# Gated graph attention block followed by two softmax graph attention layers

A Trainium2 kernel in raw Bass, and a series of changes to it. Each change is traced through the code, then its result is given.

The 3327 nodes are padded to 26 tiles of 128, handled as 13 pairs, and most float32 operands of the products are split into high and low parts (ACT writes the high part of most of the computed ones, DVE or GpSimd the low). A first pass normalises each pair into HN, transposes it on PE and fills SLB, G, RA and SR. A second pass walks 13 pairs of 13 units: GpSimd adds scores into a ring of AF slots, DVE applies the leaky slope and the mask, ACT exponentiates, PE accumulates in PSUM, and gates then form the new X. Two further layers, in a loop over LAYERS, do attention with a row maximum over 7 chunks per tile. Counting semaphores alone order the engines, and many of them start from LEAD = 14 so that the first waits on a ring slot pass.

## The inputs

The reference program's inputs, by name, type and shape:

~~~text
x: float32 [3327, 256]
adj: float32 [3327, 3327]
L0_gnn_W_sa: float32 [256, 256]
L0_gnn_a_sa: float32 [1, 512]
L0_gnn_W_gcnb: float32 [256, 256]
L0_gnn_b_gcnb: float32 [256]
L0_gnn_Wa: float32 [1, 512]
L0_gnn_ba: float32 [1]
L0_gnn_Wb: float32 [1, 512]
L0_gnn_bb: float32 [1]
L1_gnn_W_stack: float32 [2, 256, 512]
~~~

## The kernel

This version passes the check below. Parts that the changes do not touch are left out, as marked.

~~~python
from contextlib import ExitStack
import concourse.bass as bass
from concourse import mybir
F32 = mybir.dt.float32
F32R = mybir.dt.float32r
U8 = mybir.dt.uint8
ALU = mybir.AluOpType
ACT = mybir.ActivationFunctionType
AX = mybir.AxisListType.X
P = 128
N = 3327
T = (N + P - 1) // P
NP = T * P
D = 256
K = D // P
PAIRS = T // 2
LAYERS = 2
SLOPE = 0.01
EPS_LN = 1e-5
EPS_DEN = 1e-5
GX = D + 2
HX = D + 4
WC = GX + HX + 2
X_PARTS = [(0, 8), (8, 16), (16, 22), (22, T)]
UNITS = T // 2
PART_J = [(0, 16), (16, T)]
C = 512
CHUNKS = (N + C - 1) // C
WIDTH = [C] * (CHUNKS - 1) + [NP - C * (CHUNKS - 1)]
REAL = [C] * (CHUNKS - 1) + [N - C * (CHUNKS - 1)]
BODY = 2 * CHUNKS
WHT_STORES = ((PAIRS + 1) // 2, PAIRS // 2)
BACK = [(0, 7), (7, PAIRS), (PAIRS, PAIRS + 7), (PAIRS + 7, T)]
LEAD = 14
def ring(slots, last=()):
    def build(steps):
        whole = (steps - len(last)) if last else steps
        return [i % slots for i in range(whole)] + list(last)
    return build
def before(slots, i):
    n = len(slots)
    j = i - 1
    while slots[j % n] != slots[i]:
        j -= 1
    return j
STAGE = ring(6, [3])(UNITS)
WORK1 = ring(5)(UNITS)
HALF1 = ring(3, [1])(UNITS)
SBANK = ring(5)(BODY)
TBANK = ring(2)(BODY)
WORK2 = ring(5)(BODY)
HALF2 = ring(3)(BODY)
ORDER = "S0 W5 T0 S1 W6 T1 S2 S3 T2 W0 S4 T3 W1 S5 T4 W2 S6 T5 W3 T6 W4".split()
EVACUATE = {0: (1,), 1: (2, 3), 2: (4,), 3: (5,), 4: (6,)}
def two_graph_blocks(nc, xt, adjt, wx, rows, wst, out):
    ctx = ExitStack()
    with ctx:
        def sb(name, shape, dt):
            return ctx.enter_context(nc.sbuf_tensor(name, shape, dt))
        def sem(name):
            return ctx.enter_context(nc.semaphore(name))
        adj8_d = nc.dram_tensor("adj8_scratch", [PAIRS, P, T, 2 * P], U8).ap()
        whT_d = nc.dram_tensor("whT_scratch", [T, P, 2 * K * P], F32).ap()
        x1_d = nc.dram_tensor("x1_scratch", [T, P, D], F32).ap()
        X = sb("X", [P, T, D], F32)
        RA = sb("RA", [P, T, 516], F32R)
        RB = sb("RB", [P, T * 516], F32R)
        G = RB[:, :].rearrange("p (t c) -> p t c", t=T)
        WsT = RB[:, 0:2 * K * NP].rearrange("p (s k n) -> p s k n", s=2, k=K)
        ROW = sb("ROW", [P, 2, NP], F32)
        SLB = ROW[:, 0, :]
        STG = ROW[:, 1, 0:6 * C].rearrange("p (s c) -> p s c", s=6)
        WRAW0 = ROW[:, 1, 0:2 * WC].rearrange("p (k c) -> p k c", k=K)
        AROW = ROW[:, 1, 2 * WC:2 * WC + 2 * D]
        WRAW1 = ROW[:, 0, 0:K * 2 * D].rearrange("p (k c) -> p k c", k=K)
        AF = sb("AF", [P, 5, C], F32)
        HN = AF[:, 0, :].rearrange("p (h c) -> p h c", h=2)
        FR = sb("FR", [P, 9, C], F32R)
        AH, AL, RR = 0, 3, 6
        HT = [FR[:, 2 * b:2 * b + 2, :].rearrange("p s (k n) -> p s k n", k=K) for b in range(2)]
        WHS = [FR[:, 4 + 2 * b:6 + 2 * b, :].rearrange("p h (s d n) -> p h s d n", s=2, d=K) for b in range(2)]
        WSL = FR[:, 8, :].rearrange("p (s k c) -> p s k c", s=2, k=K)
        A8 = sb("A8", [P, T, 2 * P], U8)
        WX = sb("WX", [P, 2, K, WC], F32R)
        PEB = sb("PEB", [P, 2, GX], F32)
        PAB = sb("PAB", [P, 2, GX], F32)
        BIAS = sb("BIAS", [P, GX], F32)
        IDN = sb("IDN", [P, P], F32)
        MV = sb("MV", [P, T, 2], F32)
        BN = sb("BN", [P, 2, 6], F32)
        LNT = sb("LNT", [P, 6, T], F32)
        RSTD, NMR = LNT[:, 4, :], LNT[:, 5, :]
        XA = sb("XA", [P, T, 2], F32)
        SR = sb("SR", [P, T], F32)
        COL = sb("COL", [P, 48], F32)
        WV = COL[:, 0:4].rearrange("p (s k) -> p s k", s=2)
        ZZ = COL[:, 4:8].rearrange("p (h c) -> p h c", h=2)
        SG = COL[:, 8:12].rearrange("p (h c) -> p h c", h=2)
        DN = COL[:, 12:14]
        CA = COL[:, 14:16]
        MX = COL[:, 16:16 + CHUNKS]
        SM = COL[:, 24:40].rearrange("p (h c) -> p h c", h=2)
        NMX = COL[:, 40:42]
        DEN = COL[:, 42:43]
        RIN = COL[:, 43:44]
        AG = COL[:, 44:48].rearrange("p (h c) -> p h c", h=2)
        PS = ctx.enter_context(nc.psum_tensor("PS", [P, 8, C], F32))
# ... lines 108 to 125 left out
        hthi_done = sem("hthi_done")
        htlo_done = sem("htlo_done")
        sl_mm = sem("sl_mm")
        g_mm = sem("g_mm")
        h2_mm = sem("h2_mm")
        slb_done = sem("slb_done")
        ghi_done = sem("ghi_done")
        glo_done = sem("glo_done")
        h2hi_done = sem("h2hi_done")
        h2lo_done = sem("h2lo_done")
        stage_full = [sem(f"stage_full{i}") for i in range(6)]
        s_done = sem("s_done")
        bytes_out = [sem(f"bytes_out{i}") for i in range(6)]
        lr_done = sem("lr_done")
        e_done = sem("e_done")
        masked = sem("masked")
        adjr_done = sem("adjr_done")
        hi_done = sem("hi_done")
        lo_done = sem("lo_done")
        mm_done = sem("mm_done")
        first_done = sem("first_done")
        e_copied = sem("e_copied")
        a_copied = sem("a_copied")
        post1 = sem("post1")
        z_ready = sem("z_ready")
        sg_ready = sem("sg_ready")
        v_ready = sem("v_ready")
        th_ready = sem("th_ready")
        x1_ready = sem("x1_ready")
        x1_stored = sem("x1_stored")
        x_ready = sem("x_ready")
        w1_in = sem("w1_in")
        w1_hi = sem("w1_hi")
        w1_ready = sem("w1_ready")
        hn1_done = sem("hn1_done")
        tp1_done = sem("tp1_done")
        hthi1_done = sem("hthi1_done")
        htlo1_done = sem("htlo1_done")
        ws_mm = sem("ws_mm")
        wt_mm = sem("wt_mm")
        wh_mm = sem("wh_mm")
        wshi_done = sem("wshi_done")
        wslo_done = sem("wslo_done")
        wthi_done = sem("wthi_done")
        wtlo_done = sem("wtlo_done")
        whhi_done = sem("whhi_done")
        whlo_done = sem("whlo_done")
        whT_stored = [sem(f"whT_stored{b}") for b in range(2)]
# ... lines 174 to 196 left out
        def staged(pr, u):
            return pr * (16 * stage_uses[STAGE[u]]) + 16 * (STAGE[:u].count(STAGE[u]) + 1)
        @block.sync
        def _(sp):
# ... lines 201 to 208 left out
            def load_unit(pr, u, first):
                b, n = before(STAGE, u), STAGE[:u].count(STAGE[u])
                if not (first and n == 0):
                    read = sp.to_reg(pr * UNITS + (LEAD + b + 1))
                    stored = sp.to_reg(pr * (16 * stage_uses[STAGE[u]]) + 16 * n)
# ... lines 214 to 220 left out
            for u in range(UNITS):
                load_unit(0, u, True)
            with sp.Fori(1, PAIRS) as pr:
                for u in range(UNITS):
                    load_unit(pr, u, False)
# ... lines 226 to 228 left out
            def store_whT(layer, pr, b):
                reached = sp.to_reg(layer * PAIRS + pr + (1 + LEAD))
                sp.wait_ge(w_ready, 2)
                sp.wait_ge(wtlo_done, reached)
                sp.dma_start(whT_d[bass.ds(2 * pr, 2), :, :].rearrange("t p f -> p t f"),
                             FR[:, 4 + 2 * b:6 + 2 * b, :].bitcast(F32)).then_inc(whT_stored[b], 16)
            with sp.Fori(0, LAYERS) as layer:
                reached = sp.to_reg(layer * (PAIRS * BODY) + (LEAD - CHUNKS))
                sp.wait_ge(w_ready, 2)
                sp.wait_ge(t_done, reached)
                sp.dma_start(WRAW1, wst[bass.ds(layer, 1), :, :, :].rearrange("o p k c -> p (o k) c"))\
                  .then_inc(w1_in, 16)
                with sp.Fori(0, (PAIRS - 1) // 2) as half:
                    for j in range(2):
                        store_whT(layer, half * 2 + j, j)
                store_whT(layer, PAIRS - 1, 0)
                for b in range(2):
                    reached = sp.to_reg(layer * (16 * WHT_STORES[b]) + (16 * WHT_STORES[b] + 16))
                    sp.wait_ge(w_ready, 2)
                    sp.wait_ge(whT_stored[b], reached)
                with sp.Fori(0, PAIRS) as pr:
                    for h in range(2):
                        reached = sp.to_reg(layer * (PAIRS * BODY) + pr * BODY + (LEAD + CHUNKS * (h - 1)))
# ... lines 252 to 267 left out
                sp.wait_ge(t_done, LEAD + LAYERS * PAIRS * BODY - BODY + chunks)
                sp.dma_start(back[:, t0:t1, :], x1_d[t0:t1, :, :].rearrange("t p d -> p t d"))\
                  .then_inc(x1_back[i], 16)
            full = T - 1
            for i, (t0, t1) in enumerate(BACK):
                t1 = min(t1, full)
                sp.wait_ge((early_out, late_out)[i // 2], i % 2 + 1)
                sp.dma_start(out[t0 * P:t1 * P, :].rearrange("(t p) d -> p t d", p=P), X[:, t0:t1, :])\
                  .then_inc(out_stored, 16)
            sp.dma_start(out[full * P:N, :], X[0:N - full * P, full, :]).then_inc(out_stored, 16)
            sp.wait_ge(out_stored, 16 * len(BACK) + 16)
            sp.wait_ge(x1_stored, 16 * PAIRS)
        @block.gpsimd
        def _(pool):
            pool.sem_inc(alo_done, LEAD)
            nc.gpsimd.memset(IDN[:, :], 0.0).then_inc(ident0, 1)
            nc.gpsimd.memset(RA[:, :, D:D + 1].bitcast(F32), 1.0).then_inc(ones_set, 1)
            nc.gpsimd.memset(RA[:, :, D + 1:D + 2].bitcast(F32), 0.0).then_inc(ones_set, 1)
            pool.wait_ge(ident0, 1)
            nc.gpsimd.affine_select(out=IDN[:, :], in_=IDN[:, :], compare_op=ALU.not_equal, fill=1.0,
                                    base=0, pattern=[[-1, P]], channel_multiplier=1).then_inc(ident, 1)
            pool.wait_ge(slb_done, PAIRS + LEAD)
            pool.wait_ge(h2lo_done, T + LEAD)
            pool.wait_ge(htlo_done, PAIRS)
            with pool.Fori(0, PAIRS) as pr:
                for u in range(UNITS):
                    s = WORK1[u]
                    reached = pool.to_reg(pr * UNITS + (LEAD + before(WORK1, u) + 1))
                    pool.wait_ge(ident, 1)
                    pool.wait_ge(lo_done, reached)
                    nc.gpsimd.tensor_tensor(
                        AF[:, s, :].rearrange("p (j i) -> p j i", j=2),
                        SLB[:, bass.ds(pr * 256, 256)].unsqueeze(1).broadcast_to([P, 2, 256]),
                        SR[:, 2 * u:2 * u + 2].unsqueeze(2).broadcast_to([P, 2, 256]),
                        ALU.add).then_inc(s_done, 1)
                    landed = pool.to_reg(staged(pr, u))
                    pool.wait_ge(ident, 1)
                    pool.wait_ge(stage_full[STAGE[u]], landed)
                    pool.wait_ge(ident, 1)
                    pool.dma_start(adj8_d[bass.ds(pr, 1), :, 2 * u:2 * u + 2, :].rearrange("o p j i -> p (o j i)"),
                                   STG[:, STAGE[u], :]).then_inc(bytes_out[STAGE[u]], 16)
            pool.wait_ge(lo_done, PAIRS * UNITS + LEAD)
            with pool.Fori(0, LAYERS) as layer:
                with pool.Fori(0, PAIRS) as pr:
                    pool.wait_ge(x_ready, layer * T + pr * 2 + 2)
                    pool.wait_ge(tp1_done, layer * PAIRS + pr + LEAD)
                    reached = pool.to_reg(layer * (PAIRS * BODY) + LEAD)
                    pool.wait_ge(ident, 1)
                    pool.wait_ge(av_done, reached)
                    nc.gpsimd.tensor_copy(HN, X[:, bass.ds(2 * pr, 2), :]).then_inc(hn1_done, 1)
                with pool.Fori(0, PAIRS) as pr:
                    for c in range(BODY):
                        w = WIDTH[c % CHUNKS]
                        pool.wait_ge(ahi_done, layer * (PAIRS * BODY) + pr * BODY + (c + 1))
                        nc.gpsimd.tensor_tensor(FR[:, AL + HALF2[c], 0:w], AF[:, WORK2[c], 0:w],
                                                FR[:, AH + HALF2[c], 0:w].bitcast(F32), ALU.subtract)\
                          .then_inc(alo_done, 1)
            back = ROW[:, :, :].rearrange("p h (t d) -> p (h t) d", d=D)
            for i, (t0, t1) in enumerate(BACK[:2]):
                pool.wait_ge(x_ready, LAYERS * T + t1)
                pool.wait_ge(x1_back[i], 16)
                nc.gpsimd.tensor_tensor(X[:, t0:t1, :], X[:, t0:t1, :], back[:, t0:t1, :], ALU.add)\
                  .then_inc(early_out, 1)
        @block.scalar
        def _(act):
            for s in (slb_done, adjr_done, e_copied):
                act.sem_inc(s, LEAD)
            act.wait_ge(ln_in, 1)
            nc.scalar.activation(LNT[:, 1, :], LNT[:, 0, :], ACT.Sqrt).then_inc(ln_sqrt, 1)
            def normalise(pr):
                act.wait_ge(tp_done, pr + LEAD)
                for h in range(2):
                    last = nc.scalar.activation(HN[:, h, :], X[:, bass.ds(2 * pr + h, 1), :].squeeze(1),
                                                ACT.Relu, scale=RSTD[:, bass.ds(2 * pr + h, 1)],
                                                bias=NMR[:, bass.ds(2 * pr + h, 1)])
                last.then_inc(hn_done, 1)
            def transposed_high(pr, b):
                act.wait_ge(tp_done, pr + 1 + LEAD)
                if not isinstance(pr, int):
                    act.wait_ge(h2_mm, pr * 2 - 2 + LEAD)
                nc.scalar.activation(HT[b][:, 0, :, :], PS[:, 4, :].rearrange("p (k n) -> p k n", k=K),
                                     ACT.Copy).then_inc(hthi_done, 1)
            def outputs_high(pr):
                act.wait_ge(sl_mm, pr + 1)
                nc.scalar.activation(SLB[:, bass.ds(pr * 256, 256)], PS[:, 5, 0:256], ACT.Copy)\
                  .then_inc(slb_done, 1)
                for h in range(2):
                    act.wait_ge(g_mm, pr * 2 + (h + 1))
                    nc.scalar.activation(G[:, bass.ds(2 * pr + h, 1), 0:GX].squeeze(1),
                                         PS[:, h, 0:GX], ACT.Copy).then_inc(ghi_done, 1)
                for h in range(2):
                    act.wait_ge(h2_mm, pr * 2 + (h + 1) + LEAD)
                    nc.scalar.activation(RA[:, bass.ds(2 * pr + h, 1), 0:D].squeeze(1),
                                         PS[:, 2 + h, 0:D], ACT.Copy).then_inc(h2hi_done, 1)
            act.wait_ge(ln_done, 1)
            normalise(0)
            transposed_high(0, 0)
            with act.Fori(0, (PAIRS - 1) // 2) as half:
                p2 = half * 2
                for j in range(2):
                    normalise(p2 + (j + 1))
                    transposed_high(p2 + (j + 1), (j + 1) % 2)
                    outputs_high(p2 + j)
            outputs_high(PAIRS - 1)
            def exp1(pr, u):
                q, i = u // UNITS, u % UNITS
                s = AF[:, WORK1[i], :]
                act.wait_ge(lr_done, pr * UNITS + (u + 1))
                nc.scalar.activation(s, s, ACT.Exp, scale=-1.0).then_inc(e_done, 1)
            def high1(pr, u):
                q, i = u // UNITS, u % UNITS
                free = LEAD + q * UNITS + before(HALF1, i) + 1
                act.wait_ge(mm_done, pr * UNITS + free)
                act.wait_ge(stage_full[STAGE[i]], staged(pr + q, i))
                nc.scalar.activation(FR[:, RR + HALF1[i], :], STG[:, STAGE[i], :], ACT.Copy)\
                  .then_inc(adjr_done, 1)
                act.wait_ge(masked, pr * UNITS + (LEAD + u + 1))
                nc.scalar.activation(FR[:, AH + HALF1[i], :], AF[:, WORK1[i], :], ACT.Copy).then_inc(hi_done, 1)
            def post_copy(pr):
                for h in range(2):
                    if h == 0:
                        act.wait_ge(first_done, pr + 1)
                    else:
                        act.wait_ge(mm_done, pr * UNITS + (LEAD + UNITS))
                    nc.scalar.activation(PEB[:, h, :], PS[:, h, 0:GX], ACT.Copy).then_inc(e_copied, 1)
            def post_gates(pr):
                act.wait_ge(z_ready, pr + 1)
                nc.scalar.activation(SG, ZZ, ACT.Tanh, scale=0.5).then_inc(sg_ready, 1)
            def post_sigmoid(pr):
                act.wait_ge(v_ready, pr + 1)
                nc.scalar.activation(PEB[:, :, 0:D], PEB[:, :, 0:D], ACT.Tanh, scale=0.5).then_inc(th_ready, 1)
            def post_store(pr):
                act.wait_ge(x1_ready, pr + 1)
                act.dma_start(x1_d[bass.ds(2 * pr, 2), :, :].rearrange("t p d -> p t d"),
                              X[:, bass.ds(2 * pr, 2), :]).then_inc(x1_stored, 16)
            def roots(n, t0, t1):
                act.wait_ge(ln_in, n + 1)
                nc.scalar.activation(LNT[:, 1, t0:t1], LNT[:, 0, t0:t1], ACT.Sqrt).then_inc(ln_sqrt, 1)
            def normalise2(pr):
                for t in (2 * pr, 2 * pr + 1):
                    nc.scalar.activation(X[:, t, :], X[:, t, :], ACT.Relu, scale=RSTD[:, t:t + 1],
                                         bias=NMR[:, t:t + 1]).then_inc(x_ready, 1)
            def units_act(pr, post, more, final=False):
                for u in range(UNITS):
                    if u + 2 < UNITS or more:
                        exp1(pr, u + 2)
                    if u + 1 < UNITS or more:
                        high1(pr, u + 1)
                    if post and u == 0:
                        post_copy(pr - 1)
                    if post and u == 1:
                        post_gates(pr - 1)
                    if post and u == 3:
                        post_sigmoid(pr - 1)
                    if post and u == 6:
                        post_store(pr - 1)
                    if final and u == 6:
                        roots(1, 0, T - 2)
                    if final and u == 8:
                        act.wait_ge(ln_done, 2)
                        act.wait_ge(x1_stored, 16 * (PAIRS - 1))
                    if final and u >= 8:
                        normalise2(u - 8)
            exp1(0, 0)
            exp1(0, 1)
            high1(0, 0)
            units_act(0, False, True)
            with act.Fori(1, PAIRS - 1) as pr:
                units_act(pr, True, True)
            units_act(PAIRS - 1, True, False, True)
# ... lines 438 to 451 left out
            def transposed_high2(base, pr, b):
                act.wait_ge(tp1_done, base + (pr + 1) + LEAD)
                if not isinstance(pr, int):
                    act.wait_ge(wh_mm, base + (pr - 1) + LEAD)
                nc.scalar.activation(HT[b][:, 0, :, :], PS[:, 7, :].rearrange("p (k n) -> p k n", k=K),
                                     ACT.Copy).then_inc(hthi1_done, 1)
# ... lines 458 to 471 left out
            def exps(tile, h, parts):
                if parts[0] == 0:
                    act.wait_ge(max_done, tile + 1)
                for c in parts:
                    r = ROW[:, h, c * C:c * C + REAL[c]]
                    nc.scalar.activation(r, r, ACT.Exp, bias=NMX[:, h:h + 1], accum_out=SM[:, h, c:c + 1])\
                      .then_inc(p_done, 1)
            def high2(chunks, c):
                w, s = WIDTH[c % CHUNKS], HALF2[c]
                act.wait_ge(m_done, chunks + (LEAD + c + 1))
                act.wait_ge(av_done, chunks + (LEAD + before(HALF2, c) + 1))
                nc.scalar.activation(FR[:, AH + s, 0:w], AF[:, WORK2[c], 0:w], ACT.Copy).then_inc(ahi_done, 1)
            def right_part(chunks, tile, h):
                act.wait_ge(av_done, chunks + (LEAD + CHUNKS * (h + 1)))
                act.wait_ge(rin_done, tile + (h + 1))
                nc.scalar.activation(PEB[:, h % 2, 0:D], PS[:, 7, D:2 * D], ACT.Copy, scale=RIN)\
                  .then_inc(right_done, 1)
            def steps_act(chunks, tile, first, last):
                for h in range(2):
                    for k in range(CHUNKS):
                        high2(chunks, h * CHUNKS + k)
                        if k == 0 and not (first and h == 0):
                            right_part(chunks, tile, h - 1)
                        if k >= CHUNKS - 3 and not (last and h == 1):
                            exps(tile + (h + 1), 1 - h, ((0, 1), (2, 3), (4, 5, 6))[k - (CHUNKS - 3)])
            with act.Fori(0, LAYERS) as layer:
                base = layer * PAIRS
                act.wait_ge(av_done, layer * (PAIRS * BODY) + LEAD)
                transposed_high2(base, 0, 0)
                with act.Fori(0, (PAIRS - 1) // 2) as half:
                    p2 = half * 2
                    for j in range(2):
                        transposed_high2(base, p2 + (j + 1), (j + 1) % 2)
                        outputs_high2(base, layer, p2 + j, j)
                outputs_high2(base, layer, PAIRS - 1, 0)
                chunks0, tile0 = layer * (PAIRS * BODY), layer * T
# ... lines 508 to 514 left out
        def _(dve):
# ... lines 516 to 537 left out
            nc.vector.tensor_tensor(WX[:, 1, :, :], WRAW0, WX[:, 0, :, :].bitcast(F32), ALU.subtract)\
              .then_inc(w_ready, 1)
            def statistics(pr, count):
                for h in range(2):
                    last = nc.vector.bn_stats(BN[:, h, :], X[:, bass.ds(2 * pr + h, 1), :].squeeze(1))
                last.then_inc(stat, 1)
                reached = dve.to_reg(count + 1)
                dve.wait_ge(w_ready, 2)
                dve.wait_ge(stat, reached)
                for h in range(2):
                    last = nc.vector.bn_aggr(AG[:, h, :], BN[:, h, :])
                last.then_inc(stat2, 1)
                dve.wait_ge(stat2, count + 1)
                nc.vector.tensor_copy(MV[:, bass.ds(2 * pr, 2), :], AG).then_inc(stat3, 1)
                reached = dve.to_reg(count + 1)
                dve.wait_ge(w_ready, 2)
                dve.wait_ge(stat3, reached)
            def aggregate(i):
                dve.wait_ge(stat0, min(2 * i + 2, 2 * len(X_PARTS) - 1) if i else 2)
                for t in range(*X_PARTS[i]):
                    last = nc.vector.bn_aggr(MV[:, t, :], bn0[:, t, :])
                last.then_inc(stat0, 1)
            def variances(n, t0, t1):
                nc.vector.tensor_scalar(LNT[:, 0, t0:t1], MV[:, t0:t1, 1], EPS_LN, None, ALU.add)\
                  .then_inc(ln_in, 1)
            def scales(n, t0, t1):
                v, sq, r, t, rstd, nmr = (LNT[:, i, t0:t1] for i in range(6))
                step = n * 6
                dve.wait_ge(ln_sqrt, n + 1)
                nc.vector.reciprocal(r, sq).then_inc(ln_step, 1)
                dve.wait_ge(ln_step, step + 1)
                nc.vector.tensor_tensor(t, v, r, ALU.mult).then_inc(ln_step, 1)
                dve.wait_ge(ln_step, step + 2)
                nc.vector.tensor_tensor(t, t, sq, ALU.add).then_inc(ln_step, 1)
                dve.wait_ge(ln_step, step + 3)
                nc.vector.tensor_scalar(t, t, 0.5, None, ALU.mult).then_inc(ln_step, 1)
                dve.wait_ge(ln_step, step + 4)
                nc.vector.reciprocal(rstd, t).then_inc(ln_step, 1)
                dve.wait_ge(ln_step, step + 5)
                nc.vector.tensor_tensor(nmr, MV[:, t0:t1, 0], rstd, ALU.mult).then_inc(ln_step, 1)
                dve.wait_ge(ln_step, step + 6)
                nc.vector.tensor_scalar(nmr, nmr, -1.0, None, ALU.mult).then_inc(ln_done, 1)
# ... lines 580 to 591 left out
            def transposed_low(pr, b):
                dve.wait_ge(hthi_done, pr + 1)
                nc.vector.tensor_tensor(HT[b][:, 1, :, :], PS[:, 4, :].rearrange("p (k n) -> p k n", k=K),
                                        HT[b][:, 0, :, :].bitcast(F32), ALU.subtract).then_inc(htlo_done, 1)
            def outputs_low(pr):
                for h in range(2):
                    g = G[:, bass.ds(2 * pr + h, 1), :].squeeze(1)
                    dve.wait_ge(ghi_done, pr * 2 + (h + 1))
                    nc.vector.tensor_tensor(g[:, GX:2 * GX], PS[:, h, 0:GX], g[:, 0:GX].bitcast(F32),
                                            ALU.subtract).then_inc(glo_done, 1)
                for h in range(2):
                    ra = RA[:, bass.ds(2 * pr + h, 1), :].squeeze(1)
                    dve.wait_ge(h2hi_done, pr * 2 + (h + 1))
                    nc.vector.tensor_copy(XA[:, bass.ds(2 * pr + h, 1), :].squeeze(1), PS[:, 2 + h, D:D + 2])
                    nc.vector.tensor_copy(SR[:, bass.ds(2 * pr + h, 1)], PS[:, 2 + h, D + 2:D + 3])
                    nc.vector.tensor_tensor(ra[:, GX:GX + D], PS[:, 2 + h, 0:D], ra[:, 0:D].bitcast(F32),
                                            ALU.subtract).then_inc(h2lo_done, 1)
            transposed_low(0, 0)
            with dve.Fori(0, (PAIRS - 1) // 2) as half:
                p2 = half * 2
                for j in range(2):
                    transposed_low(p2 + (j + 1), (j + 1) % 2)
                    outputs_low(p2 + j)
            outputs_low(PAIRS - 1)
            def leaky1(pr, u):
                s = AF[:, WORK1[u % UNITS], :]
                dve.wait_ge(s_done, pr * UNITS + (u + 1))
                nc.vector.scalar_tensor_tensor(s, s, SLOPE, s, ALU.mult, ALU.max).then_inc(lr_done, 1)
            def mask1(pr, u):
                q, i = u // UNITS, u % UNITS
                s = AF[:, WORK1[i], :]
                dve.wait_ge(e_done, pr * UNITS + (u + 1))
                dve.wait_ge(stage_full[STAGE[i]], staged(pr + q, i))
                nc.vector.tensor_tensor(s, s, STG[:, STAGE[i], :], ALU.mult).then_inc(masked, 1)
            def low1(pr, u):
                dve.wait_ge(hi_done, pr * UNITS + (u + 1))
                nc.vector.tensor_tensor(FR[:, AL + HALF1[u], :], AF[:, WORK1[u], :],
                                        FR[:, AH + HALF1[u], :].bitcast(F32), ALU.subtract).then_inc(lo_done, 1)
            def post_bias(pr):
                for h in range(2):
                    if h == 0:
                        dve.wait_ge(first_done, pr + 1)
                    else:
                        dve.wait_ge(mm_done, pr * UNITS + (LEAD + UNITS))
                    nc.vector.tensor_tensor(PAB[:, h, :], PS[:, 2 + h, 0:GX], BIAS[:, :], ALU.add)\
                      .then_inc(a_copied, 1)
                dve.wait_ge(a_copied, pr * 2 + (LEAD + 2))
                dve.wait_ge(e_copied, pr * 2 + (LEAD + 2))
                nc.vector.tensor_tensor(ZZ, PAB[:, :, D:GX], XA[:, bass.ds(2 * pr, 2), :], ALU.add)\
                  .then_inc(z_ready, 1)
                nc.vector.tensor_scalar(DN, PEB[:, :, D], EPS_DEN, None, ALU.add).then_inc(post1, 1)
            def post_mix(pr):
                dve.wait_ge(post1, pr * 6 + 1)
                nc.vector.reciprocal(DN, DN).then_inc(post1, 1)
                dve.wait_ge(sg_ready, pr + 1)
                nc.vector.tensor_scalar(SG, SG, 0.5, 0.5, ALU.mult, ALU.add).then_inc(post1, 1)
                dve.wait_ge(post1, pr * 6 + 3)
                nc.vector.tensor_tensor(CA, SG[:, :, 0], DN, ALU.mult).then_inc(post1, 1)
                for h in range(2):
                    last = nc.vector.tensor_scalar(PAB[:, h, 0:D], PAB[:, h, 0:D], SG[:, h, 1:2], None, ALU.mult)
                last.then_inc(post1, 1)
                dve.wait_ge(post1, pr * 6 + 5)
                for h in range(2):
                    last = nc.vector.scalar_tensor_tensor(PEB[:, h, 0:D], PEB[:, h, 0:D], CA[:, h:h + 1],
                                                          PAB[:, h, 0:D], ALU.mult, ALU.add)
                last.then_inc(v_ready, 1)
            def post_x1(pr):
                x = X[:, bass.ds(2 * pr, 2), :]
                dve.wait_ge(th_ready, pr + 1)
                nc.vector.scalar_tensor_tensor(x, PEB[:, :, 0:D], 0.5, x, ALU.mult, ALU.add).then_inc(post1, 1)
                dve.wait_ge(post1, pr * 6 + 6)
                nc.vector.tensor_scalar(x, x, 0.5, None, ALU.add).then_inc(x1_ready, 1)
                reached = dve.to_reg(pr + 1)
                dve.wait_ge(w_ready, 2)
                dve.wait_ge(x1_ready, reached)
                statistics(pr, pr)
            def units_dve(pr, post, more, final=False):
                for u in range(UNITS):
                    if u + 2 < UNITS or more:
                        leaky1(pr, u + 2)
                    if u + 1 < UNITS or more:
                        mask1(pr, u + 1)
                    low1(pr, u)
                    if post and u == 0:
                        post_bias(pr - 1)
                    if post and u == 2:
                        post_mix(pr - 1)
                    if post and u == 4:
                        post_x1(pr - 1)
                    if final and u == 5:
                        variances(1, 0, T - 2)
                    if final and u == 7:
                        scales(1, 0, T - 2)
            leaky1(0, 0)
            leaky1(0, 1)
            mask1(0, 0)
            units_dve(0, False, True)
            with dve.Fori(1, PAIRS - 1) as pr:
                units_dve(pr, True, True)
            units_dve(PAIRS - 1, True, False, True)
            post_bias(PAIRS - 1)
            post_mix(PAIRS - 1)
            post_x1(PAIRS - 1)
            variances(2, T - 2, T)
            scales(2, T - 2, T)
            nc.vector.memset(ROW[:, :, N:NP], 0.0).then_inc(pad_zero, 1)
            def transposed_low2(base, pr, b):
                dve.wait_ge(hthi1_done, base + (pr + 1))
                nc.vector.tensor_tensor(HT[b][:, 1, :, :], PS[:, 7, :].rearrange("p (k n) -> p k n", k=K),
                                        HT[b][:, 0, :, :].bitcast(F32), ALU.subtract).then_inc(htlo1_done, 1)
            def outputs_low2(base, pr, b):
                dve.wait_ge(wshi_done, base + (pr + 1))
                nc.vector.tensor_tensor(WsT[:, 1, :, bass.ds(pr * 256, 256)],
                                        PS[:, 0, :].rearrange("p (k n) -> p k n", k=K),
                                        WsT[:, 0, :, bass.ds(pr * 256, 256)].bitcast(F32), ALU.subtract)\
                  .then_inc(wslo_done, 1)
                dve.wait_ge(wthi_done, base + (pr + 1))
# ... lines 709 to 718 left out
            def evacuate(chunks, tile, c):
                h, k = c // CHUNKS, c % CHUNKS
                if k == 0:
                    dve.wait_ge(t_done, chunks + (LEAD + (h - 1) * CHUNKS))
                dve.wait_ge(sc_done, chunks + (LEAD + c + 1))
                nc.vector.tensor_scalar(ROW[:, h % 2, k * C:k * C + REAL[k]], PS[:, SBANK[c % BODY], 0:REAL[k]],
                                        1.0, None, ALU.mult, ALU.max, accum_out=MX[:, k:k + 1])\
                  .then_inc(ev_done, 1)
            def maximum(chunks, tile, h):
                dve.wait_ge(ev_done, chunks + (LEAD + (h + 1) * CHUNKS))
                nc.vector.reduce_max(NMX[:, h % 2:h % 2 + 1], MX, AX, negate=True).then_inc(max_done, 1)
                reached = dve.to_reg(tile + (h + 1))
                dve.wait_ge(w_ready, 2)
                dve.wait_ge(max_done, reached)
            def mask2(chunks, tile, c):
                h, k = c // CHUNKS, c % CHUNKS
                w = WIDTH[k]
                dve.wait_ge(t_done, chunks + (LEAD + c + 1))
                if h == 0 and k * (C // P) in (PART_J[0][0], PART_J[1][0]):
                    dve.wait_ge(adj8_full[int(k > 0)], (tile + 2) * 8)
                dve.wait_ge(alo_done, chunks + (LEAD + before(WORK2, c) + 1))
                j0, j1 = k * (C // P), k * (C // P) + w // P
# ... lines 741 to 743 left out
            def row_sum(chunks, tile, h):
                dve.wait_ge(p_done, chunks + (h + 1) * CHUNKS)
                nc.vector.reduce_sum(DEN, SM[:, h % 2, 0:CHUNKS], AX).then_inc(sum_step, 1)
                dve.wait_ge(sum_step, tile + (h + 1))
                nc.vector.reciprocal(RIN, DEN).then_inc(rin_done, 1)
            def sums_out(tile, h):
                dve.wait_ge(right_done, tile + (h + 1))
                nc.vector.scalar_tensor_tensor(PAB[:, h % 2, 0:D], PS[:, 7, 0:D], RIN, PEB[:, h % 2, 0:D],
                                               ALU.mult, ALU.add).then_inc(o_read, 1)
            def residual(tile, h, x):
                dve.wait_ge(o_read, tile + (h + 1) + LEAD)
                nc.vector.tensor_tensor(PAB[:, h % 2, 0:D], PAB[:, h % 2, 0:D], x, ALU.add).then_inc(res_done, 1)
                dve.wait_ge(res_done, tile + (h + 1))
                nc.vector.scalar_tensor_tensor(x, PAB[:, h % 2, 0:D], SLOPE, PAB[:, h % 2, 0:D], ALU.mult, ALU.max)\
                  .then_inc(x_ready, 1)
            def steps_dve(chunks, tile, pr, first, last):
                for h in range(2):
                    scores = not (last and h == 1)
                    post = not (first and h == 0)
                    nxt = (h + 1) * CHUNKS
                    for k in range(CHUNKS):
                        if scores and k == 0:
                            evacuate(chunks, tile, nxt)
                        if post and k == 0:
                            row_sum(chunks, tile, h - 1)
                        mask2(chunks, tile, h * CHUNKS + k)
                        if scores and k in EVACUATE:
                            for n in EVACUATE[k]:
                                evacuate(chunks, tile, nxt + n)
                        if post and k == 0:
                            sums_out(tile, h - 1)
                        if post and k == 1:
                            residual(tile, h - 1, X[:, bass.ds(2 * pr + (h - 1), 1), :].squeeze(1))
                        if scores and k == CHUNKS - 3:
                            maximum(chunks, tile, h + 1)
            with dve.Fori(0, LAYERS) as layer:
                base = layer * PAIRS
                dve.wait_ge(w1_in, layer * 16 + 16)
# ... lines 782 to 785 left out
                transposed_low2(base, 0, 0)
                with dve.Fori(0, (PAIRS - 1) // 2) as half:
                    p2 = half * 2
                    for j in range(2):
                        transposed_low2(base, p2 + (j + 1), (j + 1) % 2)
                        outputs_low2(base, p2 + j, j)
                outputs_low2(base, PAIRS - 1, 0)
                chunks0, tile0 = layer * (PAIRS * BODY), layer * T
# ... lines 794 to 796 left out
                steps_dve(chunks0, tile0, 0, True, False)
                with dve.Fori(1, PAIRS - 1) as pr:
                    steps_dve(chunks0 + pr * BODY, tile0 + pr * 2, pr, False, False)
                steps_dve(chunks0 + (PAIRS - 1) * BODY, tile0 + (T - 2), PAIRS - 1, False, True)
# ... lines 801 to 810 left out
        def _(pe):
            for s in (tp_done, h2_mm, mm_done, tp1_done, wh_mm, sc_done, t_done, av_done):
                pe.sem_inc(s, LEAD)
            def product3(out, stationary, moving, n0=None):
                passes = [(0, 0), (0, 1), (1, 0)]
                for k in range(K):
                    for i, (a, b) in enumerate(passes):
                        last = nc.tensor.matmul(out, stationary(a, k), moving(b, k),
                                                start=(k == 0 and i == 0), stop=(k == K - 1 and i == 2))
                return last
            def transpose_pair(bank):
                for k in range(K):
                    for h in range(2):
                        last = nc.tensor.transpose(PS[:, bank, (2 * k + h) * P:(2 * k + h + 1) * P],
                                                   HN[:, h, k * P:(k + 1) * P], IDN[:, :])
                return last
            def transpose0(pr):
                pe.wait_ge(hn_done, pr + 1)
                transpose_pair(4).then_inc(tp_done, 1)
            def products0(pr, b):
                pe.wait_ge(slb_done, pr + LEAD)
                product3(PS[:, 5, 0:256], lambda a, k: WSL[:, a, k, :], lambda c, k: HT[b][:, c, k, :])\
                    .then_inc(sl_mm, 1)
# ... lines 834 to 837 left out
                for h in range(2):
                    pe.wait_ge(h2lo_done, pr * 2 + LEAD)
                    product3(PS[:, 2 + h, 0:HX], lambda a, k: HT[b][:, a, k, h * P:(h + 1) * P],
                             lambda c, k: WX[:, c, k, GX:GX + HX]).then_inc(h2_mm, 1)
# ... lines 842 to 844 left out
            with pe.Fori(0, (PAIRS - 1) // 2) as half:
                p2 = half * 2
                for j in range(2):
                    pe.wait_ge(htlo_done, p2 + (j + 1))
                    transpose0(p2 + (j + 1))
                    products0(p2 + j, j)
            pe.wait_ge(htlo_done, PAIRS)
            products0(PAIRS - 1, (PAIRS - 1) % 2)
            pe.wait_ge(glo_done, T + LEAD)
            pe.wait_ge(h2lo_done, T + LEAD)
            pe.wait_ge(ones_set, 2)
            with pe.Fori(0, PAIRS) as pr:
# ... lines 857 to 879 left out
            def transpose2(base, pr):
                pe.wait_ge(hn1_done, base + (pr + 1))
                transpose_pair(7).then_inc(tp1_done, 1)
# ... lines 883 to 942 left out
            with pe.Fori(0, LAYERS) as layer:
# ... lines 944 to 947 left out
                with pe.Fori(0, (PAIRS - 1) // 2) as half:
                    p2 = half * 2
                    for j in range(2):
                        pe.wait_ge(htlo1_done, base + (p2 + (j + 1)))
                        transpose2(base, p2 + (j + 1))
                        products2(base, p2 + j, j)
# ... lines 954 to 967 left out
def kernel(x, adj, L0_gnn_W_sa, L0_gnn_a_sa, L0_gnn_W_gcnb, L0_gnn_b_gcnb, L0_gnn_Wa, L0_gnn_ba,
# ... lines 969 to 989 left out
    args = [nc.dram_tensor(n, a.shape, mybir.dt.from_np(a.dtype), kind="ExternalInput").ap()
            for n, a in arrays.items()]
    out = nc.dram_tensor("out", (N, D), F32, kind="ExternalOutput").ap()
# ... lines 993 to 996 left out
~~~

## The check

Each version is built for the chip and then run in the instruction-level simulator with its race detector on. The run must end, and the outputs must be finite and agree with the reference within bounds. A version can fail by a data race (a PSUM bank conflict among them), a semaphore race, a deadlock, NaN or inf, wrong values, a read of memory that it has not written, or a refusal by the build. The simulator fills memory that was never written with NaN and refuses most reads of bytes that still belong to an earlier tile.

## Change 1, to the kernel above

~~~diff
--- before.py
+++ after.py
@@ -664,7 +664,7 @@
                 reached = dve.to_reg(pr + 1)
                 dve.wait_ge(w_ready, 2)
                 dve.wait_ge(x1_ready, reached)
-                statistics(pr, pr)
+                statistics(pr, PAIRS + pr)
             def units_dve(pr, post, more, final=False):
                 for u in range(UNITS):
                     if u + 2 < UNITS or more:
~~~

The change makes the call of statistics in post_x1 pass PAIRS + pr instead of pr as the count on which its waits are based. Two things are to be checked: whether stat, stat2 and stat3 can reach the counts that statistics then waits for, and whether those waits order each pair's bn_stats, bn_aggr and copy into MV through BN and AG.

`statistics` raises `stat` once per call, with `last.then_inc(stat, 1)`, and the same DVE queue then waits for `count + 1`. DVE first meets the call in `post_x1(0)`, at u == 4 of pair 1. There count is 13 + 0, so the wait asks for 14 while this call has taken `stat` from 0 to 1. The next `post_x1` is in pair 2, behind this wait, and the Trainium skill (TensorE page) calls VectorE's queue strict FIFO. The count cannot be reached.

`bn_aggr` reads BN behind that wait, and the copy of AG into MV stands behind `dve.wait_ge(stat2, count + 1)`, also 14. Neither is issued, so BN and AG meet no overlapping access.

The stop spreads. DVE has issued 2 + 13 + 5 = 20 `leaky1` steps, while ACT's `exp1(1, 7)` needs `lr_done` at 13 + 8 = 21. `low1(1, 5)` is held too, so `lo_done` stops growing. Every one of these waits on DVE, and DVE waits on an increment from its own later instructions: a deadlock.

Verdict: it deadlocks.

Result: the version deadlocked.

~~~text
DeadlockException: Deadlock detected!
simulate(): machine quiescent with 44 timeline(s) still parked — deadlock:
  core 0 I-1155: parked on SemWait { wait: SyncWait { sync_type: semaphore, id: 144, ant_name: Some("lr_done"), wait_mode: sem_ge_reg, wait_value: None, wait_reg: Some("Activation_tmp_1152") }, receive_overhead_ns: 8 }
  core 0 I-1158: parked on DeviceAcquire { device: Engine { engine: Activation, component: WAIT_STAGE }, role: OTHER, parts: DeviceParts { mask: 65535, mode: 0 } }
  core 0 I-2361: parked on SemWait { wait: SyncWait { sync_type: semaphore, id: 109, ant_name: Some("stat"), wait_mode: sem_ge_reg, wait_value: None, wait_reg: Some("DVE_tmp_2357") }, receive_overhead_ns: 7 }
[cut]
~~~

## Change 2, to the kernel above

~~~diff
--- before.py
+++ after.py
@@ -51,6 +51,7 @@
 WORK2 = ring(5)(BODY)
 HALF2 = ring(3)(BODY)
 ORDER = "S0 W5 T0 S1 W6 T1 S2 S3 T2 W0 S4 T3 W1 S5 T4 W2 S6 T5 W3 T6 W4".split()
+ORDER0 = "S0 S1 S2 S3 T0 T1 T2 W0 S4 T3 W1 S5 T4 W2 S6 T5 W3 T6 W4".split()
 EVACUATE = {0: (1,), 1: (2, 3), 2: (4,), 3: (5,), 4: (6,)}
 def two_graph_blocks(nc, xt, adjt, wx, rows, wst, out):
     ctx = ExitStack()
@@ -74,7 +75,7 @@
         AROW = ROW[:, 1, 2 * WC:2 * WC + 2 * D]
         WRAW1 = ROW[:, 0, 0:K * 2 * D].rearrange("p (k c) -> p k c", k=K)
         AF = sb("AF", [P, 5, C], F32)
-        HN = AF[:, 0, :].rearrange("p (h c) -> p h c", h=2)
+        HN = AF[:, 4, :].rearrange("p (h c) -> p h c", h=2)
         FR = sb("FR", [P, 9, C], F32R)
         AH, AL, RR = 0, 3, 6
         HT = [FR[:, 2 * b:2 * b + 2, :].rearrange("p s (k n) -> p s k n", k=K) for b in range(2)]
~~~

The change defines a list ORDER0 and moves HN from slot 0 to slot 4 of AF. Two things are to be checked: whether every transpose_pair has read HN before the WORK1 or WORK2 ring writes slot 4 of AF, and whether the last ring reads of that slot finish before the GpSimd tensor_copy writes HN in each layer.

In the first pass HN is read by `transpose_pair(4)`, whose last transpose raises `tp_done`; the Trainium skill (TensorE page) has matmuls complete in program order. `transposed_high` waits for `tp_done`, `transposed_low` for `hthi_done`, and GpSimd for `pool.wait_ge(htlo_done, PAIRS)`. So all 13 transposes have read HN before unit 0, and slot 4 is first written at unit 4. In a layer, DVE reaches `steps_dve` and its `mask2` calls only after `transposed_low2` of pair 12, whose `hthi1_done` count rests on that pair's `tp1_done`. The first place holds.

The WORK1 ring last uses slot 4 at unit 9 of pair 12. Its last reader is `low1`, and GpSimd enters the layers after `pool.wait_ge(lo_done, PAIRS * UNITS + LEAD)`, 183, which covers all 169 steps. The WORK2 ring uses slot 4 at c = 4 and 9. Before layer 1, GpSimd's last subtraction has waited for `ahi_done` at 182, so every `high2` read is over. GpSimd's own reads are covered by its wait for `av_done` at 182 + LEAD ahead of the `tensor_copy`, since `weigh` on PE raises `av_done` only after waiting for `alo_done`. `ORDER0` is read by nothing printed.

Verdict: it passes the check.

Result: the version passed the check.

## Change 3, to the kernel above

~~~diff
--- before.py
+++ after.py
@@ -341,9 +341,9 @@
                                                 ACT.Relu, scale=RSTD[:, bass.ds(2 * pr + h, 1)],
                                                 bias=NMR[:, bass.ds(2 * pr + h, 1)])
                 last.then_inc(hn_done, 1)
-            def transposed_high(pr, b):
+            def transposed_high(pr, b, peeled=0):
                 act.wait_ge(tp_done, pr + 1 + LEAD)
-                if not isinstance(pr, int):
+                if peeled or not isinstance(pr, int):
                     act.wait_ge(h2_mm, pr * 2 - 2 + LEAD)
                 nc.scalar.activation(HT[b][:, 0, :, :], PS[:, 4, :].rearrange("p (k n) -> p k n", k=K),
                                      ACT.Copy).then_inc(hthi_done, 1)
@@ -362,13 +362,18 @@
             act.wait_ge(ln_done, 1)
             normalise(0)
             transposed_high(0, 0)
-            with act.Fori(0, (PAIRS - 1) // 2) as half:
+            normalise(1)
+            with act.Fori(0, (PAIRS - 3) // 2) as half:
                 p2 = half * 2
                 for j in range(2):
-                    normalise(p2 + (j + 1))
                     transposed_high(p2 + (j + 1), (j + 1) % 2)
+                    normalise(p2 + (j + 2))
                     outputs_high(p2 + j)
-            outputs_high(PAIRS - 1)
+            transposed_high(PAIRS - 2, 1, 2)
+            normalise(PAIRS - 1)
+            outputs_high(PAIRS - 3)
+            transposed_high(PAIRS - 1, 0, 2)
+            outputs_high(PAIRS - 2)
             def exp1(pr, u):
                 q, i = u // UNITS, u % UNITS
                 s = AF[:, WORK1[i], :]
~~~

The change issues normalise one pair earlier on ACT, shortens the loop and writes its last steps out, with a peeled argument that keeps the h2_mm wait. Two things are to be checked: whether each normalise overwrites HN only after transpose0 has read the previous pair, and whether outputs_high runs for every pair, so that slb_done, ghi_done and h2hi_done reach the counts awaited.

`normalise(pr)` opens with `act.wait_ge(tp_done, pr + LEAD)`. For `normalise(1)` that is 15, one finished `transpose0`; for `normalise(p2 + (j + 2))` it is every transpose up to pair p2 + j + 1, the same count that the `transposed_high` just ahead has awaited. HN is overwritten only after its reader, so the first place holds.

The loop now runs (13 - 3) // 2 = 5 times with two steps each, so `outputs_high` covers pairs 0 to 9. The written-out steps add `outputs_high(PAIRS - 3)` and `outputs_high(PAIRS - 2)`, pairs 10 and 11. Pair 12 has its `normalise` and `transposed_high`, but its outputs are never copied.

Twelve calls leave `ghi_done` at 24, and DVE's `outputs_low(PAIRS - 1)` asks for 25. `slb_done` stands at 14 + 12 = 26 against GpSimd's `PAIRS + LEAD`, 27. `glo_done` stands at 38 against PE's `T + LEAD`, 40. ACT has moved on to `exp1(0, 0)`, which needs `lr_done` at 1; that `leaky1` is queued behind DVE's blocked `outputs_low` and also needs `s_done` from the blocked GpSimd. The circle is closed.

Verdict: it deadlocks.

Result: the version deadlocked.

~~~text
DeadlockException: Deadlock detected!
simulate(): machine quiescent with 17 timeline(s) still parked — deadlock:
  core 0 I-2143: parked on SemWait { wait: SyncWait { sync_type: semaphore, id: 127, ant_name: Some("ghi_done"), wait_mode: sem_ge_imm, wait_value: Some(25), wait_reg: None }, receive_overhead_ns: 7 }
  core 0 I-2145: parked on DeviceAcquire { device: Engine { engine: DVE, component: WAIT_STAGE }, role: OTHER, parts: DeviceParts { mask: 65535, mode: 0 } }
  core 0 I-2147: parked on DeviceAcquire { device: Engine { engine: DVE, component: WAIT_STAGE }, role: OTHER, parts: DeviceParts { mask: 65535, mode: 0 } }
  core 0 I-2148: parked on DeviceAcquire { device: Engine { engine: DVE, component: WAIT_STAGE }, role: OTHER, parts: DeviceParts { mask: 65535, mode: 0 } }
[cut]
~~~
